# A change to a kernel

A Trainium2 kernel in raw Bass. Each change is traced through the code before it is run; then its result is given, and at the end why.

## The inputs

From the reference program:

~~~python
kernel_name = 'mk_recurrent_d1_jaxref_r8_2b962f'
~~~

The reference program's inputs, by name, type and shape:

~~~text
L0_attn_x: float32 [16, 256, 128]
L0_attn_wq: float32 [32, 4, 4]
L0_attn_wk: float32 [32, 4, 4]
L0_attn_wv: float32 [32, 4, 4]
L0_attn_wi: float32 [4, 384]
L0_attn_bi: float32 [4]
L0_attn_wf: float32 [4, 384]
L0_attn_bf: float32 [4]
L0_attn_ln_w: float32 [128]
L0_ffn_router_w: float32 [128, 8]
L0_ffn_router_b: float32 [8]
L0_ffn_w1: float32 [8, 128, 1024]
L0_ffn_b1: float32 [8, 1024]
L0_ffn_w2: float32 [8, 512, 128]
L0_ffn_b2: float32 [8, 128]
~~~

## The kernel

This version passes the check below. Parts that the changes do not touch are left out, as marked.

~~~python
from contextlib import ExitStack
import concourse.bass as bass
from concourse import mybir
F32 = mybir.dt.float32
F32R = mybir.dt.float32r
BF16 = mybir.dt.bfloat16
I32 = mybir.dt.int32
ALU = mybir.AluOpType
ACT = mybir.ActivationFunctionType
AX = mybir.AxisListType
P = 128
def mlstm_moe_block(nc, x, wq, wk, wv, wi, bi, wf, bf, ln_w, router_w, router_b, w1, b1, w2, b2, out):
    B, S, D = x.shape
    NTOK = B * S
    T = NTOK // P
    NH = bi.shape[0]
    DH = D // NH
    DA = DH + 1
    E = w1.shape[0]
    H2 = w1.shape[2]
    HID = H2 // 2
    HC = HID // P
    R = B * NH
    NBLK = T + E - 1
    NX = 4
    CH = 3
    assert NBLK % CH == 0 and S == 2 * P and D == P and R == 64
    NCH = NBLK // CH
    XG = 4
# ... lines 30 to 39 stand in the diff
    BIG = 3.0e38
    xs_dram = nc.dram_tensor("xs_sorted", (NBLK * P, D), F32).ap()
    ys_dram = nc.dram_tensor("ys_sorted", (NBLK * P, D), F32).ap()
    x_t = x.rearrange("b (k p) d -> p (b k) d", p=P)
    out_t = out.rearrange("b (k p) d -> p (b k) d", p=P)
    ctx = ExitStack()
    with ctx:
        def sb(name, shape, dt=F32):
            return ctx.enter_context(nc.sbuf_tensor(name, shape, dt))
        def sem(name):
            return ctx.enter_context(nc.semaphore(name))
        x_sb = sb("x_sb", [P, T, D])
        xn = sb("xn", [P, T, D])
        yg = xn
        xnT = sb("xnT", [P, NTOK])
        u_all = sb("u_all", [P, T, NH, DA])
        w1_sb = sb("w1_sb", [P, E * H2])
# ... lines 57 to 63 left out
        zeros = sb("zeros", [P, S])
# ... lines 65 to 69 left out
        blk_start = sb("blk_start", [P, NBLK])
        row_i = sb("row_i", [P, 1], I32)
        row_m = sb("row_m", [P, 1], I32)
        row_e = sb("row_e", [P, 1])
        nat = sb("nat", [P, 3, 4])
# ... lines 75 to 78 left out
        gates_raw = sb("gates_raw", [2 * NH, 3 * D])
        gates_w = sb("gates_w", [2 * NH, D])
        gate_cols = sb("gate_cols", [P, GW + P])
        gate_bias = sb("gate_bias", [1, 2 * R])
        rw_sb = sb("rw_sb", [P, E])
        rb_sb = sb("rb_sb", [P, E])
        gamma = sb("gamma", [P, D])
        b_parts = sb("b_parts", [P, H2 + D], BF16)
        stats = sb("stats", [P, T, 6])
        mv = sb("mv", [P, T, 2])
        NR = 64
        veps = sb("veps", [P, NR])
# ... lines 91 to 94 left out
        rstd = sb("rstd", [P, T])
        nmr = sb("nmr", [P, T])
# ... lines 97 to 99 left out
        oh = sb("oh", [P, E, T], BF16)
        cnt = sb("cnt", [P, E, T])
        csum = sb("csum", [P, E, T])
        pos3 = sb("pos3", [P, E, T])
        ecount = sb("ecount", [P, E])
        ecount_i = sb("ecount_i", [P, E], I32)
        epad_i = sb("epad_i", [P, E], I32)
        epad = sb("epad", [P, E])
        eend = sb("eend", [P, E])
        edelta = sb("edelta", [P, E])
        posf = sb("posf", [P, T])
        pos = sb("pos", [P, T], I32)
        bcmp = sb("bcmp", [P, NBLK, E])
        bexp = sb("bexp", [P, NBLK])
        bexp_i = sb("bexp_i", [P, NBLK], I32)
        bhot = sb("bhot", [P, NBLK], BF16)
        bhot_x = sb("bhot_x", [P, NBLK, P], BF16)
        ig = sb("ig", [R, S])
        fg = sb("fg", [R, S])
        ga = sb("ga", [R, S])
        gb = sb("gb", [R, S])
        gc = sb("gc", [R, S])
        lf = sb("lf", [R, S])
        fsum = sb("fsum", [R, S])
        gg = sb("gg", [R, S])
        mm = sb("mm", [R, S])
        nm = sb("nm", [R, S])
        nm2 = sb("nm2", [P, S], F32R)
        eo_row = sb("eo_row", [R, P])
        w_row = sb("w_row", [R, P])
        fl_row = sb("fl_row", [R, S])
        tm = sb("tm", [P, 6, R])
# ... lines 132 to 141 left out
        sq = cm[:, 1, :, :, :].rearrange("p k h s -> p (k h s)").rearrange("p (t h d) -> p t h d", t=GT, h=NH)
        ssum = sb("ssum", [P, GT * NH])
        den = sb("den", [P, GT * NH])
        rden = sb("rden", [P, GT * NH])
        coef = sb("coef", [P, GT * NH])
        xsT = sb("xsT", [P, 2, P])
# ... lines 148 to 160 stand in the diff
        s_w2 = sem("s_w2")
        s_chain = sem("s_chain")
        s_nat = sem("s_nat")
        s_wT = sem("s_wT")
        s_wbd = sem("s_wbd")
        s_gw = sem("s_gw")
        s_xn = sem("s_xn")
        s_xT = sem("s_xT")
        s_xTe = sem("s_xTe")
        s_lg = sem("s_lg")
        s_gp = sem("s_gp")
        s_oh = sem("s_oh")
        s_cnt = sem("s_cnt")
        s_pos = sem("s_pos")
        s_scat = sem("s_scat")
        s_bexp = sem("s_bexp")
        s_bhot = sem("s_bhot")
        s_abs = sem("s_abs")
        s_u = sem("s_u")
        s_w = sem("s_w")
        s_ln = sem("s_ln")
        s_mm = sem("s_mm")
        s_rows = sem("s_rows")
# ... lines 184 to 199 left out
        s_oe = sem("s_oe")
# ... lines 201 to 212 left out
        s_yg = [sem(f"s_yg{i}") for i in range(NG)]
        s_norm = sem("s_norm")
        s_yt = sem("s_yt")
        s_fin = sem("s_fin")
        s_out = sem("s_out")
        NSMALL = 12
        block = ctx.enter_context(nc.Block())
        @block.sync
# ... lines 221 to 246 stand in the diff
                             ys_sb[:, c % 2, :, :]).then_inc(s_yst[c % 2], 16)
            sp.wait_ge(s_scat, 16 * T)
            for c in range(NCH):
                if c >= NX:
                    sp.wait_ge(s_xsp, (c - NX + 1) * CH)
                sp.dma_start(xs_sb[:, c % NX, :, :],
                             xs_dram[c * CH * P:(c + 1) * CH * P, :].rearrange("(n p) d -> p n d", p=P)).then_inc(s_xs[c % NX], 16)
                if c >= NX - 1:
# ... lines 255 to 263 stand in the diff
            pool.memset(zeros[:, :], 0.0).then_inc(s_zero, 1)
            pool.memset(ident[:, :], 0.0).then_inc(s_const, 1)
            pool.memset(block4[:, :], 1.0).then_inc(s_const, 1)
# ... lines 267 to 273 left out
            pool.affine_select(out=b4, in_=b4, compare_op=ALU.is_ge, fill=0.0,
                               base=0, pattern=[[-4, P // 4], [0, 4]], channel_multiplier=1).then_inc(s_const, 1)
            pool.affine_select(out=head_mask[:, :, :], in_=head_mask[:, :, :], compare_op=ALU.is_ge, fill=0.0,
                               base=0, pattern=[[-DH, NH], [0, DA]], channel_multiplier=1).then_inc(s_const, 1)
            pool.affine_select(out=pick_f[:, :], in_=pick_f[:, :], compare_op=ALU.not_equal, fill=1.0,
                               base=0, pattern=[[-1, R]], channel_multiplier=1).then_inc(s_const, 1)
# ... lines 280 to 284 left out
            pool.affine_select(out=head_mask[:, :, :], in_=head_mask[:, :, :], compare_op=ALU.is_ge, fill=0.0,
                               base=DH - 1, pattern=[[DH, NH], [0, DA]], channel_multiplier=-1).then_inc(s_const, 1)
            pool.affine_select(out=pick_f[:, :], in_=pick_f[:, :], compare_op=ALU.not_equal, fill=1.0,
                               base=-R, pattern=[[-1, R]], channel_multiplier=1).then_inc(s_const, 1)
# ... lines 289 to 291 left out
                      allow_small_or_imprecise_dtypes=True).then_inc(s_const, 1)
            pool.iota(blk_start[:, :], [[P, NBLK]], base=0, channel_multiplier=0,
                      allow_small_or_imprecise_dtypes=True).then_inc(s_const, 1)
# ... lines 295 to 305 stand in the diff
                if b >= 2:
                    pool.wait_ge(s_stp, b - 1)
                pool.tensor_tensor(vw[:, b % 2, :, :], va[:, b % 2, 0, :, :],
                                   tm[:, 3, NH * b:NH * (b + 1)].unsqueeze(2).to_broadcast([P, NH, DA]),
                                   ALU.mult).then_inc(s_vw, 1)
                for k in range(2):
                    pool.wait_ge(s_dm, 2 * b + k + 1)
                    d = dm[:, b % 2, k, :, :]
                    pool.affine_select(out=d, in_=d, compare_op=ALU.is_ge, fill=0.0, base=0,
# ... lines 315 to 344 stand in the diff
                    act.wait_ge(s_o, b - 1)
                act.activation(kT[:, b % 2, :], bank[0][:, S:2 * S], ACT.Copy)
                for h in range(NH):
                    hs = slice(h * DH, (h + 1) * DH)
                    act.activation(qm[hs, b % 2, h, :], bank[0][hs, 0:S], ACT.Copy)
                act.activation(q1[:, b % 2, :], bank[0][:, P:S], ACT.Copy).then_inc(s_qke, 1)
            def decay(b):
# ... lines 352 to 355 left out
                for k in range(2):
                    for h in range(NH):
                        src = bank[2 + h // 2][:, (h % 2) * S + k * P:(h % 2) * S + (k + 1) * P]
# ... lines 359 to 373 stand in the diff
                    act.wait_ge(s_uu, j - 1)
                act.activation(th[:, j % 2, :], bank[2 * (j % 2) + 1][:, :], ACT.Tanh, scale=0.5).then_inc(s_th, 1)
            def prodT(j):
# ... lines 377 to 379 left out
                act.activation(uT[:, j % 2, :, :], bank[5][:, :], ACT.Copy, scale=0.5).then_inc(s_ute, 1)
            for j in range(NBLK + 1):
                if j < NBLK:
# ... lines 383 to 392 stand in the diff
            def link(ins):
                chain[0] += 1
                ins.then_inc(s_chain, 1)
                dve.wait_ge(s_chain, chain[0])
            def rsqrt(v, n):
                a, b, y, y2 = ra[:, 0:n], rb_[:, 0:n], ry[:, 0:n], ry2[:, 0:n]
                link(dve.tensor_scalar(a.bitcast(I32), v.bitcast(I32), 1, None, ALU.logical_shift_right))
                link(dve.tensor_scalar(y.bitcast(I32), a.bitcast(I32), -1.0, float(0x5F3759DF), ALU.mult, ALU.add))
                for _ in range(3):
                    link(dve.tensor_tensor(a, y, y, ALU.mult))
                    link(dve.scalar_tensor_tensor(b, a, -0.5, v, ALU.mult, ALU.mult))
                    link(dve.scalar_tensor_tensor(y2, b, 1.5, y, ALU.add, ALU.mult))
                    y, y2 = y2, y
                return y
            for g in range(LG):
                for t in range(g * TL, (g + 1) * TL):
                    if t % TG == 0:
                        dve.wait_ge(s_x[t // TG], 16)
                    last = dve.bn_stats(stats[:, t, :], x_sb[:, t, :])
                link(last)
                for t in range(g * TL, (g + 1) * TL):
                    last = dve.bn_aggr(mv[:, t, :], stats[:, t, :])
                link(last)
                gs = slice(g * TL, (g + 1) * TL)
# ... lines 417 to 424 stand in the diff
                    dve.wait_ge(s_small, 16 * NSMALL)
                    dve.wait_ge(s_const, 18)
                    for n in range(3):
                        dve.tensor_tensor(natbd[:, n, :].rearrange("p (g i) -> p g i", i=4),
                                          block4[:, :].rearrange("p (g i) -> p g i", i=4),
                                          nat[:, n, :].unsqueeze(1).to_broadcast([P, P // 4, 4]),
                                          ALU.mult).then_inc(s_nat, 1)
                    link(dve.tensor_tensor(gates_w[:, :], gates_raw[:, 0:D], gates_raw[:, D:2 * D], ALU.add))
                    dve.tensor_tensor(gates_raw[:, 0:D], gates_w[:, :], gates_raw[:, 2 * D:3 * D], ALU.add).then_inc(s_nat, 1)
                    dve.memset(gate_cols[:, :], 0.0).then_inc(s_chain, 1)
                    chain[0] += 1
                    dve.tensor_copy(pick[:, :], pick_f[:, :]).then_inc(s_nat, 1)
                    dve.tensor_scalar(gamma[:, :], gamma[:, :], 1.0, None, ALU.add).then_inc(s_chain, 1)
# ... lines 438 to 440 left out
                    dve.wait_ge(s_chain, chain[0])
                    dve.tensor_copy(row_e[:, :], row_m[:, :]).then_inc(s_chain, 1)
# ... lines 443 to 463 stand in the diff
            link(dve.tensor_reduce(rmax[:, :], lg[:, :, :], AX.X, ALU.max))
            link(dve.tensor_tensor(r1[:, :, :], lg[:, :, :], rmax[:, :].unsqueeze(2).to_broadcast([P, T, E]), ALU.is_equal))
            link(dve.tensor_tensor(lg[:, :, :], r1[:, :, :], desc8[:, :].unsqueeze(1).to_broadcast([P, T, E]), ALU.mult))
# ... lines 467 to 515 stand in the diff
            dve.wait_ge(s_tmp, 1)
# ... lines 517 to 522 stand in the diff
                    dve.wait_ge(s_o, b - 1)
                    dve.wait_ge(s_vw, b - 1)
                dve.tensor_copy(va[:, b % 2, :, :, 0:DH],
                                bank[1][:, :].rearrange("p (k h d) -> p k h d", k=2, d=DH)[:, :, 0:NH, :]).then_inc(s_ve, 1)
                dve.tensor_copy(kt[:, b % 2, :], bank[1][:, P:2 * P]).then_inc(s_ve2, 1)
            def scores(b):
                for k in range(2):
# ... lines 530 to 533 left out
                    dve.tensor_tensor(cm[:, b % 2, k, :, :], dm[:, b % 2, k, :, :],
                                      bank[4 + k][:, :].rearrange("p (h s) -> p h s", h=NH), ALU.mult).then_inc(s_cm, 1)
            def state(b):
# ... lines 537 to 539 left out
                dve.tensor_tensor(st[:, b % 2, :, :], head_mask[:, :, :],
                                  bank[6][:, 0:NH * DA].rearrange("p (h d) -> p h d", h=NH), ALU.mult).then_inc(s_st, 1)
            def outputs(b):
                dve.wait_ge(s_o, b + 1)
                hd = "p (h d) -> p h d"
                n = NH * DA
                dve.tensor_copy(u_all[:, 2 * b, :, :], bank[7][:, 0:n].rearrange(hd, h=NH))
                link(dve.tensor_tensor(ot[:, :, :], bank[7][:, 2 * n:3 * n].rearrange(hd, h=NH),
                                       tm[:, 2, NH * b:NH * (b + 1)].unsqueeze(2).to_broadcast([P, NH, DA]), ALU.mult))
                dve.tensor_tensor(u_all[:, 2 * b + 1, :, :], ot[:, :, :], bank[7][:, n:2 * n].rearrange(hd, h=NH),
                                  ALU.add).then_inc(s_oe, 1)
            def attention(b0, b1_):
                evac_v(b0)
                for b in range(b0, b1_):
                    state(b)
                    scores(b)
# ... lines 556 to 587 stand in the diff
                if j >= 2:
                    dve.wait_ge(s_h, j - 1)
                dve.tensor_copy(xsT[:, j % 2, :], bank[4][:, 0:P]).then_inc(s_xse, 1)
            def product(j):
# ... lines 592 to 594 left out
                dve.scalar_tensor_tensor(uu[:, j % 2, :], th[:, j % 2, :], 1.0, bank[2 * (j % 2)][:, :],
                                         ALU.add, ALU.mult).then_inc(s_uu, 1)
            def evac_y(j):
                dve.wait_ge(s_yp, j + 1)
# ... lines 599 to 605 stand in the diff
                    evac_xs(j + 1)
                if j < NBLK:
# ... lines 608 to 630 stand in the diff
                    last = pe.transpose(bank[q % 2][:, i * P:(i + 1) * P], xn[:, 4 * q + i, :], ident[:, :])
                last.then_inc(s_xT, 1)
            def logits(q):
                pe.wait_ge(s_xTe, q + 1)
                for t in range(4 * q, 4 * q + 4):
                    last = pe.matmul(bank[2][:, t * E:(t + 1) * E], xnT[:, t * P:(t + 1) * P], rw_sb[:, :],
# ... lines 637 to 639 left out
            def gates(b):
                pe.matmul(bank[6][:, 0:S], gate_cols[:, GW - NH * b:GW - NH * b + P], xnT[:, b * S:(b + 1) * S],
                          start=(b == 0), stop=False)
            pe.wait_ge(s_const, 18)
            for q in range(T // 4):
                transposes(q)
                if q == 0:
                    pe.wait_ge(s_nat, 5)
                    for n in range(3):
                        pe.transpose(bank[4][:, n * P:(n + 1) * P], natbd[:, n, :], ident[:, :])
# ... lines 650 to 665 stand in the diff
                last = pe.transpose(bank[7][:, n * R:(n + 1) * R], v, idr)
            last.then_inc(s_tmp, 1)
            def project(b):
                xb = xnT[:, b * S:(b + 1) * S]
                if b >= 1:
                    pe.wait_ge(s_qke, b)
                pe.matmul(bank[0][:, 0:S], wbd[:, 0, :], xb, start=True, stop=True)
                pe.matmul(bank[0][:, S:2 * S], wvk[:, 1, :], xb, start=True, stop=True).then_inc(s_qkp, 1)
# ... lines 674 to 677 left out
                pe.matmul(bank[1][:, 2 * P:3 * P], xnT[:, b * S + P:(b + 1) * S], wvk[:, 0, :], start=True, stop=True).then_inc(s_vp, 1)
# ... lines 679 to 685 left out
            def attention(b0, b1_):
                project(b0)
                for b in range(b0, b1_):
                    pe.wait_ge(s_qke, b + 1)
                    if b >= 1:
                        pe.wait_ge(s_cm, 2 * b)
                    for k in range(2):
                        pe.matmul(bank[4 + k][:, :], kT[:, b % 2, k * P:(k + 1) * P],
                                  qm[:, b % 2, :, k * P:(k + 1) * P], start=True, stop=True).then_inc(s_sc, 1)
                    pe.wait_ge(s_vw, b + 1)
                    pe.wait_ge(s_ve2, b + 1)
                    if b >= 1:
                        pe.wait_ge(s_st, b)
                    pe.matmul(bank[6][:, 0:NH * DA], kt[:, b % 2, :],
                              vw[:, b % 2, :, :].rearrange("p h d -> p (h d)"), start=True, stop=True).then_inc(s_stp, 1)
                    if b + 1 < b1_:
                        project(b + 1)
                    if b >= 1:
                        pe.wait_ge(s_oe, b)
                    n = NH * DA
                    for k in range(2):
                        pe.wait_ge(s_cm, 2 * b + k + 1)
                        for h in range(NH):
                            pe.matmul(bank[7][:, k * n + h * DA:k * n + (h + 1) * DA], cm[:, b % 2, k, h, :],
                                      va[:, b % 2, k, h, :], start=True, stop=True)
                    pe.wait_ge(s_st, b + 1)
                    pe.matmul(bank[7][:, 2 * n:3 * n], q1[:, b % 2, :],
                              st[:, b % 2, :, :].rearrange("p h d -> p (h d)"), start=True, stop=True).then_inc(s_o, 1)
# ... lines 714 to 737 left out
            def down(j, e2):
# ... lines 739 to 741 left out
                yb = bank[6][:, 0:D]
                pe.matmul(yb, bhot_x[:, j, :], b_parts[:, H2:H2 + D], start=True, stop=False)
                for c in range(HC):
                    last = pe.matmul(yb, uT[:, j % 2, c, :], w2_sb[:, bass.ds(e2 + c * D, D)],
                                     start=False, stop=(c == HC - 1))
# ... lines 747 to 752 stand in the diff
            for j in range(NBLK + 2):
                if j + 1 < NBLK:
                    rowsT(j + 1)
                if j < NBLK:
                    e = pe.value_load(bexp_i[0:1, j:j + 1], min_val=0, max_val=E - 1)
                    hidden(j, e * H2)
                if 1 <= j <= NBLK:
                    productT(j - 1)
                if j >= 2:
                    e = pe.value_load(bexp_i[0:1, j - 2:j - 1], min_val=0, max_val=E - 1)
# ... lines 763 to 782 left out
~~~

## The check

Each version is built for the chip and then run in the instruction-level simulator with its race detector on. The run must end, and the outputs must be finite and agree with the reference within bounds. A version can fail by a data race, a semaphore race, a deadlock, NaN or inf, wrong values, a read of memory that it has not written, or a refusal by the build. The simulator fills memory that was never written with NaN and refuses most reads of bytes that still belong to an earlier tile.

## Change 1, to the kernel above

~~~diff
--- before.py
+++ after.py
@@ -30,10 +30,10 @@
     TG = T // XG
     LG = 2
     TL = T // LG
-    BA = 8
-    BG = 4
-    NG = B // BG
-    GT = 2 * BG
+    BA = 9
+    GROUPS = [(0, 4), (4, 4), (8, 4), (12, 2), (14, 2)]
+    NG = len(GROUPS)
+    GT = 8
     EPS_LN = 1e-5
     EPS_N = 1e-8
     GW = R - NH
@@ -148,13 +148,17 @@
         th = dm[:, 0, :, :, :].rearrange("p k h s -> p k (h s)")
         uT = dm[:, 1, :, :, :]
         uu = cm[:, 0, :, :, :].rearrange("p k h s -> p k (h s)")
-        yt = w1_sb[:, 0:T * D].rearrange("p (g t d) -> p g t d", g=NG, d=D)
+        yt = w1_sb[:, 0:T * D].rearrange("p (t d) -> p t d", d=D)
         b_f = dm[0:E, :, :, :, :].rearrange("p a k h s -> p (a k h s)")[:, 0:H2 + D]
         b_r = cm[0:E, :, :, :, :].rearrange("p a k h s -> p (a k h s)")[:, 0:H2 + D]
         bank = [ctx.enter_context(nc.psum_tensor(f"bank{i}", [P, 512], F32)) for i in range(8)]
         s_x = [sem(f"s_x{i}") for i in range(XG)]
         s_small = sem("s_small")
         s_const = sem("s_const")
+        s_bp = sem("s_bp")
+        s_xna = sem("s_xna")
+        s_rs = sem("s_rs")
+        s_ig = sem("s_ig")
         s_zero = sem("s_zero")
         s_fill = sem("s_fill")
         s_w1 = sem("s_w1")
@@ -221,26 +225,13 @@
         def _(sp):
             for i in range(XG):
                 sp.dma_start(x_sb[:, i * TG:(i + 1) * TG, :], x_t[:, i * TG:(i + 1) * TG, :]).then_inc(s_x[i], 16)
-                if i == 0:
-                    for n, w in enumerate((wq, wk, wv)):
-                        sp.dma_start(nat[:, n, :], w.rearrange("h o i -> (h o) i")).then_inc(s_small, 16)
-                    sp.dma_start(rw_sb[:, :], router_w).then_inc(s_small, 16)
-                    sp.dma_start(rb_sb[:, :], router_b.partition_broadcast(P)).then_inc(s_small, 16)
-                    sp.dma_start(gates_raw[0:NH, :], wi).then_inc(s_small, 16)
-                    sp.dma_start(gates_raw[NH:2 * NH, :], wf).then_inc(s_small, 16)
-                    for n, v in enumerate((bi, bf)):
-                        sp.dma_start(gate_bias[0:1, n * R:(n + 1) * R].rearrange("p (b h) -> p b h", h=NH),
-                                     v.partition_broadcast(B).unsqueeze(0)).then_inc(s_small, 16)
-                    sp.dma_start(gamma[:, :], ln_w.partition_broadcast(P)).then_inc(s_small, 16)
-                    sp.dma_start(b_f[:, 0:H2], b1).then_inc(s_small, 16)
-                    sp.dma_start(b_f[:, H2:H2 + D], b2).then_inc(s_small, 16)
-            sp.wait_ge(s_zero, 1)
-            sp.dma_start(xs_dram.rearrange("(n p) d -> p n d", p=P),
-                         zeros[:, 0:D].unsqueeze(1).to_broadcast([P, NBLK, D])).then_inc(s_fill, 16)
             for e in range(E):
                 sp.dma_start(w1_sb[:, e * H2:(e + 1) * H2], w1[e]).then_inc(s_w1, 16)
             sp.dma_start(w2_sb[:, :].rearrange("p (e c d) -> p e c d", e=E, c=HC),
                          w2.rearrange("e (c p) d -> p e c d", p=P)).then_inc(s_w2, 16)
+            sp.wait_ge(s_zero, 1)
+            sp.dma_start(xs_dram.rearrange("(n p) d -> p n d", p=P),
+                         zeros[:, 0:D].unsqueeze(1).to_broadcast([P, NBLK, D])).then_inc(s_fill, 16)
             def store(c):
                 sp.wait_ge(s_ye, CH * (c + 1))
                 sp.dma_start(ys_dram[c * CH * P:(c + 1) * CH * P, :].rearrange("(n p) d -> p n d", p=P),
@@ -255,9 +246,10 @@
                     store(c - NX + 1)
             for c in range(NCH - NX + 1, NCH):
                 store(c)
-            for g in range(NG):
+            for g, (b0, nb) in enumerate(GROUPS):
+                ts = slice(2 * b0, 2 * (b0 + nb))
                 sp.wait_ge(s_fin, g + 1)
-                sp.dma_start(out_t[:, g * GT:(g + 1) * GT, :], yt[:, g, :, :]).then_inc(s_out, 16)
+                sp.dma_start(out_t[:, ts, :], yt[:, ts, :]).then_inc(s_out, 16)
             sp.wait_ge(s_out, 16 * NG)
         @block.gpsimd
         def _(pool):
@@ -295,11 +287,21 @@
             pool.iota(row_i[:, :], [[0, 1]], base=0, channel_multiplier=1).then_inc(s_const, 1)
             pool.memset(va[:, :, :, :, DH:DA], 1.0).then_inc(s_ones, 1)
             pool.memset(qm[:, :, :, :], 0.0).then_inc(s_ones, 1)
-            pool.wait_ge(s_fill, 16)
-            pool.wait_ge(s_pos, 1)
-            for t in range(T):
-                pool.indirect_dma_start(xs_dram, bass.IndirectOffsetOnAxis(ap=pos[:, t:t + 1], axis=0),
-                                        xn[:, t, :], None).then_inc(s_scat, 16)
+            pool.wait_ge(s_small, 16 * NSMALL)
+            pool.memset(b_parts[:, :], 0.0).then_inc(s_bp, 1)
+            pool.wait_ge(s_bp, 1)
+            pool.tensor_copy(b_parts[0:E, :], b_f).then_inc(s_bp, 1)
+            pool.wait_ge(s_bp, 2)
+            pool.tensor_tensor(b_r, b_f, b_parts[0:E, :], ALU.subtract).then_inc(s_bp, 1)
+            pool.wait_ge(s_bp, 3)
+            pool.tensor_copy(b_parts[32:32 + E, :], b_r).then_inc(s_bp, 1)
+            pool.wait_ge(s_bp, 4)
+            pool.tensor_copy(b_f, b_parts[32:32 + E, :]).then_inc(s_bp, 1)
+            pool.wait_ge(s_bp, 5)
+            pool.tensor_tensor(b_r, b_r, b_f, ALU.subtract).then_inc(s_bp, 1)
+            pool.wait_ge(s_bp, 6)
+            pool.tensor_copy(b_parts[64:64 + E, :], b_r).then_inc(s_bp, 1)
+            pool.wait_ge(s_bp, 7)
             def batch_masks(b):
                 pool.wait_ge(s_ve, b + 1)
                 pool.wait_ge(s_tm, 1)
@@ -315,30 +317,61 @@
                                        pattern=[[0, NH], [1, P]], channel_multiplier=-1).then_inc(s_dsel, 1)
             for b in range(BA):
                 batch_masks(b)
+                if b == 0:
+                    pool.wait_ge(s_fill, 16)
+                    pool.wait_ge(s_pos, 1)
+                else:
+                    for t in range((b - 1) * T // (BA - 1), b * T // (BA - 1)):
+                        pool.indirect_dma_start(xs_dram, bass.IndirectOffsetOnAxis(ap=pos[:, t:t + 1], axis=0),
+                                                xn[:, t, :], None).then_inc(s_scat, 16)
+            batch_masks(BA)
             pool.wait_ge(s_yst[0], 16 * ((NCH + 1) // 2))
             pool.wait_ge(s_yst[1], 16 * (NCH // 2))
-            per = T // (B - BA)
             for b in range(BA, B):
-                for t in range((b - BA) * per, (b - BA + 1) * per):
+                for t in range((b - BA) * T // (B - BA), (b - BA + 1) * T // (B - BA)):
+                    g = [2 * b0 <= t < 2 * (b0 + nb) for b0, nb in GROUPS].index(True)
                     pool.indirect_dma_start(yg[:, t, :], None, ys_dram,
                                             bass.IndirectOffsetOnAxis(ap=pos[:, t:t + 1], axis=0))\
-                        .then_inc(s_yg[t // GT], 16)
-                batch_masks(b)
+                        .then_inc(s_yg[g], 16)
+                if b + 1 < B:
+                    batch_masks(b + 1)
         @block.scalar
         def _(act):
-            for q in range(T // 4):
-                act.wait_ge(s_xT, q + 1)
-                act.activation(xnT[:, q * 512:(q + 1) * 512], bank[q % 2][:, :], ACT.Copy).then_inc(s_xTe, 1)
+            for n, w in enumerate((wq, wk, wv)):
+                act.dma_start(nat[:, n, :], w.rearrange("h o i -> (h o) i")).then_inc(s_small, 16)
+            act.dma_start(rw_sb[:, :], router_w).then_inc(s_small, 16)
+            act.dma_start(gates_raw[0:NH, :], wi).then_inc(s_small, 16)
+            act.dma_start(gates_raw[NH:2 * NH, :], wf).then_inc(s_small, 16)
+            for n, v in enumerate((bf, bi)):
+                act.dma_start(gate_bias[0:1, n * R:(n + 1) * R].rearrange("p (b h) -> p b h", h=NH),
+                              v.partition_broadcast(B).unsqueeze(0)).then_inc(s_small, 16)
+            act.dma_start(rb_sb[:, :], router_b.partition_broadcast(P)).then_inc(s_small, 16)
+            act.dma_start(gamma[:, :], ln_w.partition_broadcast(P)).then_inc(s_small, 16)
+            act.dma_start(b_f[:, 0:H2], b1).then_inc(s_small, 16)
+            act.dma_start(b_f[:, H2:H2 + D], b2).then_inc(s_small, 16)
+            for g in range(LG):
+                act.wait_ge(s_rs, g + 1)
+                for t in range(g * TL + 1, (g + 1) * TL, 2):
+                    act.activation(xn[:, t, :], x_sb[:, t, :], ACT.Identity, scale=rstd[:, t:t + 1],
+                                   bias=nmr[:, t:t + 1]).then_inc(s_xna, 1)
+                    if t % 4 == 3 and t // 4 >= 1:
+                        q = t // 4 - 1
+                        act.wait_ge(s_xT, q + 1)
+                        act.activation(xnT[:, q * 512:(q + 1) * 512], bank[q % 2][:, :], ACT.Copy).then_inc(s_xTe, 1)
+            q = T // 4 - 1
+            act.wait_ge(s_xT, q + 1)
+            act.activation(xnT[:, q * 512:(q + 1) * 512], bank[q % 2][:, :], ACT.Copy).then_inc(s_xTe, 1)
+            act.wait_ge(s_gp, 1)
+            act.activation(ga[:, :], bank[6][0:R, 0:S], ACT.Abs).then_inc(s_abs, 1)
             act.wait_ge(s_abs, 1)
             act.activation(gb[:, :], ga[:, :], ACT.Exp, scale=-1.0).then_inc(s_u, 1)
+            act.activation(ig[:, :], bank[6][R:2 * R, 0:S], ACT.Copy).then_inc(s_ig, 1)
             act.wait_ge(s_w, 1)
             act.activation(lf[:, :], gc[:, :], ACT.Ln).then_inc(s_ln, 1)
-            act.wait_ge(s_mm, 1)
+            act.wait_ge(s_mm, 2)
+            act.activation(w_row[:, :], gg[:, 0:P], ACT.Exp, bias=nm[:, P - 1:P]).then_inc(s_rows, 1)
             act.activation(eo_row[:, :], mm[:, P:S], ACT.Exp, scale=-1.0, bias=mm[:, P - 1:P]).then_inc(s_rows, 1)
-            act.activation(w_row[:, :], gg[:, 0:P], ACT.Exp, bias=nm[:, P - 1:P]).then_inc(s_rows, 1)
             act.activation(fl_row[:, :], ga[:, :], ACT.Exp, scale=-1.0).then_inc(s_rows, 1)
-            act.wait_ge(s_bhot, 1)
-            act.activation(bhot_x[:, :, :], bhot[:, :].unsqueeze(2).to_broadcast([P, NBLK, P]), ACT.Copy).then_inc(s_bexp, 1)
             def evac_qk(b):
                 act.wait_ge(s_qkp, b + 1)
                 if b >= 2:
@@ -359,15 +392,20 @@
                         last = act.activation(dm[:, b % 2, k, h, :], src, ACT.Exp,
                                               bias=tm[:, k, NH * b + h:NH * b + h + 1])
                     last.then_inc(s_dm, 1)
-            def attention(b0, b1_):
+            def attention(b0, b1_, finish={}):
                 evac_qk(b0)
                 decay(b0)
                 for b in range(b0, b1_):
                     if b + 1 < b1_:
                         evac_qk(b + 1)
                         decay(b + 1)
+                    if b in finish:
+                        tanh_y(finish[b])
             act.wait_ge(s_ones, 2)
+            act.wait_ge(s_bp, 7)
             attention(0, BA)
+            act.wait_ge(s_bhot, 1)
+            act.activation(bhot_x[:, :, :], bhot[:, :].unsqueeze(2).to_broadcast([P, NBLK, P]), ACT.Copy).then_inc(s_bexp, 1)
             def glu(j):
                 act.wait_ge(s_h, j + 1)
                 if j >= 2:
@@ -383,10 +421,14 @@
                     glu(j)
                 if j >= 1:
                     prodT(j - 1)
-            attention(BA, B)
-            for g in range(NG):
-                act.wait_ge(s_yg[g], 16 * GT)
-                act.activation(yt[:, g, :, :], yg[:, g * GT:(g + 1) * GT, :], ACT.Tanh, scale=0.5).then_inc(s_yt, 1)
+            def tanh_y(g):
+                b0, nb = GROUPS[g]
+                ts = slice(2 * b0, 2 * (b0 + nb))
+                act.wait_ge(s_yg[g], 16 * 2 * nb)
+                act.activation(yt[:, ts, :], yg[:, ts, :], ACT.Tanh, scale=0.5).then_inc(s_yt, 1)
+            attention(BA, B, {11: 0, 13: 1, 15: 2})
+            for g in range(3, NG):
+                tanh_y(g)
         @block.vector
         def _(dve):
             chain = [0]
@@ -417,8 +459,9 @@
                 link(dve.tensor_scalar(veps[:, 0:TL], mv[:, gs, 1], EPS_LN, None, ALU.add))
                 y = rsqrt(veps[:, 0:TL], TL)
                 link(dve.tensor_copy(rstd[:, gs], y))
-                link(dve.scalar_tensor_tensor(nmr[:, gs], mv[:, gs, 0], -1.0, rstd[:, gs], ALU.mult, ALU.mult))
-                for t in range(g * TL, (g + 1) * TL):
+                dve.scalar_tensor_tensor(nmr[:, gs], mv[:, gs, 0], -1.0, rstd[:, gs], ALU.mult, ALU.mult).then_inc(s_rs, 1)
+                dve.wait_ge(s_rs, g + 1)
+                for t in range(g * TL, (g + 1) * TL, 2):
                     dve.tensor_scalar(xn[:, t, :], x_sb[:, t, :], rstd[:, t:t + 1], nmr[:, t:t + 1],
                                       ALU.mult, ALU.add).then_inc(s_xn, 1)
                 if g == 0:
@@ -443,21 +486,14 @@
                     chain[0] += 1
                     dve.wait_ge(s_wT, 1)
                     link(dve.tensor_copy(wbd[:, :, :], bank[4][:, 0:3 * P].rearrange("p (n m) -> p n m", n=3)))
-                    link(dve.tensor_copy(gate_cols[:, GW:GW + NH], bank[4][:, 3 * P:3 * P + NH]))
-                    link(dve.tensor_copy(gate_cols[:, GW + R:GW + R + NH], bank[4][:, 3 * P + NH:3 * P + 2 * NH]))
+                    link(dve.tensor_copy(gate_cols[:, GW + R:GW + R + NH], bank[4][:, 3 * P:3 * P + NH]))
+                    link(dve.tensor_copy(gate_cols[:, GW:GW + NH], bank[4][:, 3 * P + NH:3 * P + 2 * NH]))
                     link(dve.tensor_scalar(wvk[:, 1, :], wbd[:, 1, :], float(DH) ** -0.5, None, ALU.mult))
                     link(dve.tensor_reduce(vmean[:, :], wbd[:, 2, :].rearrange("p (h d) -> p h d", h=NH), AX.X, ALU.add))
                     link(dve.tensor_scalar(vmean[:, :], vmean[:, :], -1.0 / DH, None, ALU.mult))
                     dve.tensor_tensor(wvk[:, 0, :].rearrange("p (h d) -> p h d", h=NH),
                                       wbd[:, 2, :].rearrange("p (h d) -> p h d", h=NH),
                                       vmean[:, :].unsqueeze(2).to_broadcast([P, NH, DH]), ALU.add).then_inc(s_wbd, 1)
-            link(dve.memset(b_parts[:, :], 0.0))
-            link(dve.tensor_copy(b_parts[0:E, :], b_f[:, :]))
-            link(dve.tensor_tensor(b_r[:, :], b_f[:, :], b_parts[0:E, :], ALU.subtract))
-            link(dve.tensor_copy(b_parts[32:32 + E, :], b_r[:, :]))
-            link(dve.tensor_copy(b_f[:, :], b_parts[32:32 + E, :]))
-            link(dve.tensor_tensor(b_r[:, :], b_r[:, :], b_f[:, :], ALU.subtract))
-            link(dve.tensor_copy(b_parts[64:64 + E, :], b_r[:, :]))
             dve.wait_ge(s_lg, 1)
             link(dve.tensor_tensor(lg[:, :, :], bank[2][:, 0:T * E].rearrange("p (t e) -> p t e", e=E),
                                    rb_sb[:, :].unsqueeze(1).to_broadcast([P, T, E]), ALU.add))
@@ -467,49 +503,21 @@
             link(dve.tensor_reduce(rmax[:, :], lg[:, :, :], AX.X, ALU.max))
             dve.tensor_tensor(oh[:, :, :].rearrange("p e t -> p t e"), rmax[:, :].unsqueeze(2).to_broadcast([P, T, E]),
                               desc8[:, :].unsqueeze(1).to_broadcast([P, T, E]), ALU.is_equal).then_inc(s_oh, 1)
+            dve.wait_ge(s_u, 1)
+            link(dve.tensor_scalar(gc[:, :], gb[:, :], 1.0, None, ALU.add))
+            dve.scalar_tensor_tensor(gb[:, :], gc[:, :], -1.0, gb[:, :], ALU.add, ALU.subtract).then_inc(s_w, 1)
             dve.wait_ge(s_cnt, 1)
             link(dve.tensor_copy(cnt[:, :, :], bank[3][:, 0:E * T].rearrange("p (e t) -> p e t", e=E)))
-            flat = "p e t -> p (e t)"
-            link(dve.tensor_tensor_scan(csum[:, :, :].rearrange(flat), cnt[:, :, :].rearrange(flat),
-                                        zeros[:, 0:E * T], 0.0, ALU.add, ALU.add))
-            link(dve.tensor_reduce(ecount[:, :], cnt[:, :, :], AX.X, ALU.add))
-            link(dve.tensor_scalar(ecount_i[:, :], ecount[:, :], float(P - 1), None, ALU.add))
-            link(dve.tensor_scalar(epad_i[:, :], ecount_i[:, :], 7, 7, ALU.logical_shift_right, ALU.logical_shift_left))
-            link(dve.tensor_copy(epad[:, :], epad_i[:, :]))
-            link(dve.tensor_tensor_scan(eend[:, :], epad[:, :], zeros[:, 0:E], 0.0, ALU.add, ALU.add))
-            link(dve.tensor_tensor(edelta[:, :], eend[:, :], epad[:, :], ALU.subtract))
-            link(dve.tensor_tensor(edelta[:, :], edelta[:, :], csum[:, :, T - 1], ALU.subtract))
-            link(dve.tensor_tensor(edelta[:, :], edelta[:, :], ecount[:, :], ALU.add))
-            link(dve.tensor_tensor(csum[:, :, :], csum[:, :, :], cnt[:, :, :], ALU.subtract))
-            link(dve.tensor_tensor(csum[:, :, :], csum[:, :, :], edelta[:, :].unsqueeze(2).to_broadcast([P, E, T]), ALU.add))
-            link(dve.tensor_tensor(pos3[:, :, :], csum[:, :, :], bank[3][:, E * T:2 * E * T].rearrange("p (e t) -> p e t", e=E), ALU.add))
-            link(dve.tensor_tensor(pos3[:, :, :], pos3[:, :, :], oh[:, :, :], ALU.mult))
-            link(dve.tensor_reduce(posf[:, :], pos3[:, :, :].rearrange("p e t -> p t e"), AX.X, ALU.add))
-            dve.tensor_copy(pos[:, :], posf[:, :]).then_inc(s_pos, 1)
-            link(dve.tensor_tensor(bcmp[:, :, :], blk_start[:, :].unsqueeze(2).to_broadcast([P, NBLK, E]),
-                                   eend[:, :].unsqueeze(1).to_broadcast([P, NBLK, E]), ALU.is_ge))
-            link(dve.tensor_reduce(bexp[:, :], bcmp[:, :, :], AX.X, ALU.add))
-            link(dve.tensor_scalar(bexp[:, :], bexp[:, :], float(E - 1), None, ALU.min))
-            link(dve.tensor_copy(bexp_i[:, :], bexp[:, :]))
-            dve.tensor_scalar(bhot[:, :], bexp[:, :], row_e[:, :], None, ALU.is_equal).then_inc(s_bhot, 1)
-            dve.wait_ge(s_gp, 1)
-            link(dve.tensor_copy(ig[:, :], bank[6][0:R, 0:S]))
-            link(dve.tensor_copy(fg[:, :], bank[6][R:2 * R, 0:S]))
-            link(dve.tensor_scalar(gb[:, :], fg[:, :], -1.0, None, ALU.mult))
-            dve.tensor_tensor(ga[:, :], fg[:, :], gb[:, :], ALU.max).then_inc(s_abs, 1)
-            dve.wait_ge(s_u, 1)
-            link(dve.tensor_scalar(gc[:, :], gb[:, :], 1.0, None, ALU.add))
-            dve.scalar_tensor_tensor(ga[:, :], gc[:, :], -1.0, gb[:, :], ALU.add, ALU.subtract).then_inc(s_w, 1)
+            link(dve.tensor_copy(pos3[:, :, :], bank[3][:, E * T:2 * E * T].rearrange("p (e t) -> p e t", e=E)))
             dve.wait_ge(s_ln, 1)
             dve.wait_ge(s_w, 1)
-            link(dve.reciprocal(gb[:, :], gc[:, :]))
-            link(dve.tensor_tensor(gb[:, :], ga[:, :], gb[:, :], ALU.mult))
-            link(dve.tensor_tensor(gc[:, :], lf[:, :], gb[:, :], ALU.subtract))
-            link(dve.scalar_tensor_tensor(lf[:, :], fg[:, :], 0.0, gc[:, :], ALU.min, ALU.subtract))
+            link(dve.tensor_tensor(gc[:, :], gb[:, :], lf[:, :], ALU.subtract))
+            link(dve.scalar_tensor_tensor(lf[:, :], bank[6][0:R, 0:S], 0.0, gc[:, :], ALU.min, ALU.add))
             link(dve.tensor_tensor_scan(fsum[:, :], lf[:, :], zeros[0:R, :], 0.0, ALU.add, ALU.add))
+            dve.wait_ge(s_ig, 1)
             link(dve.tensor_tensor(gg[:, :], ig[:, :], fsum[:, :], ALU.subtract))
             link(dve.tensor_tensor_scan(mm[:, :], gg[:, :], gg[:, :], -BIG, ALU.max, ALU.max))
-            link(dve.tensor_tensor(ga[:, :], fsum[:, :], mm[:, :], ALU.add))
+            dve.tensor_tensor(ga[:, :], fsum[:, :], mm[:, :], ALU.add).then_inc(s_mm, 1)
             link(dve.tensor_scalar(nm[:, :], mm[:, :], -1.0, None, ALU.mult))
             link(dve.tensor_copy(nm2[0:R, :], nm[:, :]))
             dve.tensor_tensor(nm2[R:2 * R, :], nm[:, :], nm2[0:R, :].bitcast(F32), ALU.subtract).then_inc(s_mm, 1)
@@ -517,6 +525,34 @@
             dve.tensor_copy(tm[:, :, :], bank[7][:, 0:6 * R].rearrange("p (n r) -> p n r", n=6)).then_inc(s_tm, 1)
             dve.wait_ge(s_tm, 1)
             dve.wait_ge(s_ones, 2)
+            dve.wait_ge(s_bp, 7)
+            def routing(part):
+                flat = "p e t -> p (e t)"
+                if part == 0:
+                    link(dve.tensor_tensor_scan(csum[:, :, :].rearrange(flat), cnt[:, :, :].rearrange(flat),
+                                                zeros[:, 0:E * T], 0.0, ALU.add, ALU.add))
+                    link(dve.tensor_reduce(ecount[:, :], cnt[:, :, :], AX.X, ALU.add))
+                if part == 1:
+                    link(dve.tensor_scalar(ecount_i[:, :], ecount[:, :], float(P - 1), None, ALU.add))
+                    link(dve.tensor_scalar(epad_i[:, :], ecount_i[:, :], 7, 7, ALU.logical_shift_right, ALU.logical_shift_left))
+                    link(dve.tensor_copy(epad[:, :], epad_i[:, :]))
+                    link(dve.tensor_tensor_scan(eend[:, :], epad[:, :], zeros[:, 0:E], 0.0, ALU.add, ALU.add))
+                    link(dve.tensor_tensor(edelta[:, :], eend[:, :], epad[:, :], ALU.subtract))
+                    link(dve.tensor_tensor(edelta[:, :], edelta[:, :], csum[:, :, T - 1], ALU.subtract))
+                    link(dve.tensor_tensor(edelta[:, :], edelta[:, :], ecount[:, :], ALU.add))
+                    link(dve.tensor_tensor(csum[:, :, :], csum[:, :, :], cnt[:, :, :], ALU.subtract))
+                    link(dve.tensor_tensor(csum[:, :, :], csum[:, :, :], edelta[:, :].unsqueeze(2).to_broadcast([P, E, T]), ALU.add))
+                    link(dve.tensor_tensor(pos3[:, :, :], pos3[:, :, :], csum[:, :, :], ALU.add))
+                    link(dve.tensor_tensor(pos3[:, :, :], pos3[:, :, :], oh[:, :, :], ALU.mult))
+                    link(dve.tensor_reduce(posf[:, :], pos3[:, :, :].rearrange("p e t -> p t e"), AX.X, ALU.add))
+                    dve.tensor_copy(pos[:, :], posf[:, :]).then_inc(s_pos, 1)
+                if part == 2:
+                    link(dve.tensor_tensor(bcmp[:, :, :], blk_start[:, :].unsqueeze(2).to_broadcast([P, NBLK, E]),
+                                           eend[:, :].unsqueeze(1).to_broadcast([P, NBLK, E]), ALU.is_ge))
+                    link(dve.tensor_reduce(bexp[:, :], bcmp[:, :, :], AX.X, ALU.add))
+                    link(dve.tensor_scalar(bexp[:, :], bexp[:, :], float(E - 1), None, ALU.min))
+                    link(dve.tensor_copy(bexp_i[:, :], bexp[:, :]))
+                    dve.tensor_scalar(bhot[:, :], bexp[:, :], row_e[:, :], None, ALU.is_equal).then_inc(s_bhot, 1)
             def evac_v(b):
                 dve.wait_ge(s_vp, b + 1)
                 if b >= 2:
@@ -556,32 +592,55 @@
                     if b + 1 < b1_:
                         evac_v(b + 1)
                     outputs(b)
-            def normalise(g):
-                ts = slice(g * GT, (g + 1) * GT)
-                uv = u_all[:, ts, :, 0:DH]
-                n = GT * NH
-                dve.wait_ge(s_oe, BG * (g + 1))
-                link(dve.tensor_tensor(sq[:, :, :, :], uv, uv, ALU.mult))
-                link(dve.tensor_reduce(ssum[:, :], sq[:, :, :, :], AX.X, ALU.add))
-                rs = u_all[:, ts, :, DH]
-                dn = den[:, :].rearrange("p (t h) -> p t h", h=NH)
-                rd = rden[:, :].rearrange("p (t h) -> p t h", h=NH)
-                link(dve.tensor_scalar(rd, rs, -1.0, None, ALU.mult))
-                link(dve.tensor_tensor(dn, rd, rs, ALU.max))
-                fl = tm[:, 4:6, g * BG * NH:(g + 1) * BG * NH].rearrange("p k (b h) -> p b k h", h=NH)
-                link(dve.tensor_tensor(den[:, :].rearrange("p (b k h) -> p b k h", k=2, h=NH),
-                                       den[:, :].rearrange("p (b k h) -> p b k h", k=2, h=NH), fl, ALU.max))
-                link(dve.tensor_scalar(den[:, :], den[:, :], EPS_N, None, ALU.add))
-                link(dve.reciprocal(rden[:, :], den[:, :]))
-                link(dve.scalar_tensor_tensor(ssum[:, :], ssum[:, :], 1.0 / DH, rden[:, :], ALU.mult, ALU.mult))
-                link(dve.tensor_tensor(ssum[:, :], ssum[:, :], rden[:, :], ALU.mult))
-                link(dve.tensor_scalar(veps[:, 0:n], ssum[:, :], EPS_LN, None, ALU.add))
-                y = rsqrt(veps[:, 0:n], n)
-                link(dve.scalar_tensor_tensor(coef[:, :], y, 0.5, rden[:, :], ALU.mult, ALU.mult))
-                link(dve.tensor_tensor(sq[:, :, :, :], uv,
-                                       coef[:, :].rearrange("p (t h) -> p t h", h=NH).unsqueeze(3).to_broadcast([P, GT, NH, DH]), ALU.mult))
-                link(dve.tensor_tensor(uv, sq[:, :, :, :],
-                                       gamma[:, :].rearrange("p (h d) -> p h d", h=NH).unsqueeze(1).to_broadcast([P, GT, NH, DH]), ALU.mult))
+                    if b in (0, 1, 2):
+                        routing(b)
+                    for step, g, part in {11: [("n", 2, 0), ("n", 2, 1), ("f", 0, 0)], 12: [("n", 2, 2), ("n", 2, 3)],
+                                          13: [("n", 3, 0), ("n", 3, 1), ("f", 1, 0)],
+                                          14: [("n", 3, 2), ("n", 3, 3)]}.get(b, []):
+                        if step == "n":
+                            normalise(g, part)
+                        else:
+                            finish(g)
+            def normalise(g, part):
+                b0, nb = GROUPS[g]
+                nt = 2 * nb
+                n = nt * NH
+                uv = u_all[:, 2 * b0:2 * b0 + nt, :, 0:DH]
+                rs = u_all[:, 2 * b0:2 * b0 + nt, :, DH]
+                dn = den[:, 0:n].rearrange("p (t h) -> p t h", h=NH)
+                rd = rden[:, 0:n].rearrange("p (t h) -> p t h", h=NH)
+                if part == 0:
+                    dve.wait_ge(s_oe, b0 + nb)
+                    link(dve.tensor_tensor(sq[:, 0:nt, :, :], uv, uv, ALU.mult))
+                    link(dve.tensor_reduce(ssum[:, 0:n], sq[:, 0:nt, :, :], AX.X, ALU.add))
+                if part == 1:
+                    link(dve.tensor_scalar(rd, rs, -1.0, None, ALU.mult))
+                    link(dve.tensor_tensor(dn, rd, rs, ALU.max))
+                    fl = tm[:, 4:6, b0 * NH:(b0 + nb) * NH].rearrange("p k (b h) -> p b k h", h=NH)
+                    d4 = den[:, 0:n].rearrange("p (b k h) -> p b k h", k=2, h=NH)
+                    link(dve.tensor_tensor(d4, d4, fl, ALU.max))
+                    link(dve.tensor_scalar(den[:, 0:n], den[:, 0:n], EPS_N, None, ALU.add))
+                    link(dve.reciprocal(rden[:, 0:n], den[:, 0:n]))
+                    link(dve.scalar_tensor_tensor(ssum[:, 0:n], ssum[:, 0:n], 1.0 / DH, rden[:, 0:n], ALU.mult, ALU.mult))
+                    link(dve.tensor_tensor(ssum[:, 0:n], ssum[:, 0:n], rden[:, 0:n], ALU.mult))
+                    link(dve.tensor_scalar(veps[:, 0:n], ssum[:, 0:n], EPS_LN, None, ALU.add))
+                if part == 2:
+                    y = rsqrt(veps[:, 0:n], n)
+                    link(dve.scalar_tensor_tensor(coef[:, 0:n], y, 0.5, rden[:, 0:n], ALU.mult, ALU.mult))
+                if part == 3:
+                    link(dve.tensor_tensor(sq[:, 0:nt, :, :], uv,
+                                           coef[:, 0:n].rearrange("p (t h) -> p t h", h=NH).unsqueeze(3).to_broadcast([P, nt, NH, DH]), ALU.mult))
+                    link(dve.tensor_tensor(uv, sq[:, 0:nt, :, :],
+                                           gamma[:, :].rearrange("p (h d) -> p h d", h=NH).unsqueeze(1).to_broadcast([P, nt, NH, DH]), ALU.mult))
+            def finish(g):
+                b0, nb = GROUPS[g]
+                ts = slice(2 * b0, 2 * (b0 + nb))
+                y = yt[:, ts, :]
+                hd = "p t (h d) -> p t h d"
+                dve.wait_ge(s_yt, g + 1)
+                link(dve.scalar_tensor_tensor(y, y, 1.0, yg[:, ts, :], ALU.add, ALU.mult))
+                link(dve.tensor_tensor(y.rearrange(hd, h=NH), y.rearrange(hd, h=NH), u_all[:, ts, :, 0:DH], ALU.mult))
+                dve.tensor_tensor(y, y, x_sb[:, ts, :], ALU.add).then_inc(s_fin, 1)
             attention(0, BA)
             def evac_xs(j):
                 dve.wait_ge(s_xsp, j + 1)
@@ -599,7 +658,6 @@
                 if j >= 2 * CH and j % CH == 0:
                     dve.wait_ge(s_yst[j // CH % 2], 16 * (j // CH // 2))
                 dve.tensor_copy(ys_sb[:, (j // CH) % 2, j % CH, :], bank[6][:, 0:D]).then_inc(s_ye, 1)
-            NA = BA // BG
             evac_xs(0)
             for j in range(NBLK + 2):
                 if j + 1 < NBLK:
@@ -608,23 +666,18 @@
                     product(j)
                 if j >= 2:
                     evac_y(j - 2)
-                if j in (6, 16):
-                    normalise((j - 6) // 10)
+                if 4 <= j < 20 and j % 2 == 0:
+                    normalise((j - 4) // 8, (j - 4) // 2 % 4)
             attention(BA, B)
-            for g in range(NG):
-                if g >= NA:
-                    normalise(g)
-                ts = slice(g * GT, (g + 1) * GT)
-                y = yt[:, g, :, :]
-                dve.wait_ge(s_yt, g + 1)
-                link(dve.scalar_tensor_tensor(y, y, 1.0, yg[:, ts, :], ALU.add, ALU.mult))
-                hd = "p t (h d) -> p t h d"
-                link(dve.tensor_tensor(y.rearrange(hd, h=NH), y.rearrange(hd, h=NH), u_all[:, ts, :, 0:DH], ALU.mult))
-                dve.tensor_tensor(y, y, x_sb[:, ts, :], ALU.add).then_inc(s_fin, 1)
+            for part in range(4):
+                normalise(4, part)
+            for g in range(2, NG):
+                finish(g)
         @block.tensor
         def _(pe):
             def transposes(q):
-                pe.wait_ge(s_xn, 4 * (q + 1))
+                pe.wait_ge(s_xn, 2 * (q + 1))
+                pe.wait_ge(s_xna, 2 * (q + 1))
                 if q >= 2:
                     pe.wait_ge(s_xTe, q - 1)
                 for i in range(4):
@@ -650,16 +703,22 @@
                     pe.transpose(bank[4][:, 3 * P:3 * P + 2 * NH], gates_raw[:, 0:D], ident[0:2 * NH, 0:2 * NH]).then_inc(s_wT, 1)
                 if q >= 1:
                     logits(q - 1)
+                if q == T // 8:
+                    pe.wait_ge(s_wbd, 1)
+                    for b in range(2 * q):
+                        gates(b)
+                elif q > T // 8:
+                    gates(2 * q - 2)
+                    gates(2 * q - 1)
             logits(T // 4 - 1)
-            pe.wait_ge(s_wbd, 1)
-            for b in range(B):
-                gates(b)
+            gates(B - 2)
+            gates(B - 1)
             pe.matmul(bank[6][:, 0:S], gate_bias[0:1, :], onesrow[0:1, :], start=False, stop=True).then_inc(s_gp, 1)
             pe.wait_ge(s_oh, 1)
             ohf = oh[:, :, :].rearrange("p e t -> p (e t)")
             pe.matmul(bank[3][:, 0:E * T], ones_bf[:, :], ohf, start=True, stop=True)
             pe.matmul(bank[3][:, E * T:2 * E * T], tril[:, :], ohf, start=True, stop=True).then_inc(s_cnt, 1)
-            pe.wait_ge(s_mm, 1)
+            pe.wait_ge(s_mm, 2)
             pe.wait_ge(s_rows, 3)
             idr = ident[0:R, 0:R]
             for n, v in enumerate((gg[:, 0:P], gg[:, P:S], eo_row[:, :], w_row[:, :], fl_row[:, 0:P], fl_row[:, P:S])):
@@ -747,6 +806,7 @@
                 last.then_inc(s_yp, 1)
             pe.wait_ge(s_w1, 16 * E)
             pe.wait_ge(s_w2, 16)
+            pe.wait_ge(s_bp, 7)
             pe.wait_ge(s_bexp, 1)
             experts = []
             rowsT(0)
~~~

### Trace

1. The hunks, in order.
 - Constants: BA 8→9; GROUPS replaces BG, and NG becomes `len(GROUPS)`; GT is fixed at 8.
 - `yt` becomes [P, T, D]; new semaphores s_bp, s_xna, s_rs, s_ig.
 - SP: the small loads leave its queue, and the xs_dram zero fill moves behind the w1 and w2 loads. The output stores go by GROUPS.
 - Pool: builds b_parts. The scatters move into the mask loop, behind the s_fill and s_pos waits; the gathers are re-split.
 - ACT: issues the small loads, writes the odd xn tiles, runs Abs from bank 6 and the `ig` copy. bhot_x moves behind attention, and tanh_y goes inside it.
 - DVE: even xn tiles only, gate rows swapped, shorter log-sigmoid, routing split into three parts inside attention, normalise split into four.
 - PE: s_xn and s_xna counts, gates interleaved, s_mm raised to 2, an s_bp wait.

2. Shapes. R = 64 and S = 256. DA = DH + 1, with B·NH = 64 and groups that end at batch 16, gives B = 16, NH = 4, T = 32, TL = 16. bank[3] holds 2·E·T columns, so E = 8 fits 512; NBLK = 39 is then divisible by 3.

3. Small loads. `s_small` counts 3 + 1 + 2 + 2 + 1 + 1 + 2 = 12 transfers, equal to NSMALL. They sit first on the ACT queue, with no wait before them. Closed.

4. LayerNorm split. Can ACT and PE block each other? ACT takes t = 1, 3, 5, 7, then waits `s_xT` 1. PE `transposes(0)` needs `s_xn` 2 and `s_xna` 2, which t = 0, 2 and t = 1, 3 supply. At t = 11 ACT waits `s_xT` 2, which needs xna 4, already given. At t = 19 it waits `s_xT` 4, which needs xna 8 from group 0 and `s_xTe` 2. At t = 31 it waits for q = 6; q = 7 follows the loop. rstd is linked and nmr increments s_rs before either engine reads it. No cycle there.

5. Gates. At q = 4 PE has run `logits(3)`, hence `s_xTe` ≥ 4, and runs gates 0 to 7, which are xnT columns 0 to 2047, quads 0 to 3. At q = 7 it runs gates 12 and 13, quad 6, covered by `logits(6)`. After `logits(7)` come gates 14 and 15. start is set only for b = 0. The row swap is matched: bf goes to the first R bias columns, and wi to `GW + R`. Consistent.

6. Log-sigmoid. `gb` becomes (gc − 1) − u, then gc = gb − ln, then min(f, 0) + gc; leaving out the division by 1 + u touches only a rounding term. DVE reads bank[6][0:R] after s_ln, and the only ACT read of the other rows precedes Ln on the same strict FIFO queue and lies in other quadrants; the Trainium skill's PSUM page allows different quadrants at once. `ga` is rewritten after `s_u` 1, by which time ACT has read it, and fl_row waits `s_mm` 2. Each operand is legal: only one PSUM tensor in the instruction.

7. b_parts on Pool. The page on the GPSIMD engine says consecutive Pool instructions are no barrier between cores. Does the cross-partition copy from rows 0.. to rows 32.. have its wait? Each step waits on the previous s_bp value, 1 to 7. All operands are in SBUF. dm and cm are first reused by ACT and DVE after `wait_ge(s_bp, 7)`, and PE waits too. The aliasing closes.

8. Scatter loop. Trips: b = 0 runs
 `batch_masks(b)` then `pool.wait_ge(s_fill, 16)` and `pool.wait_ge(s_pos, 1)`;
 b = 1 to 8 each scatter 4 tiles, 32 in all, as `16 * T` needs. s_fill depends only on s_zero and on SP's queue, so it arrives. What increments s_pos? The old block is removed; the only increment left is
 `dve.tensor_copy(pos[:, :], posf[:, :]).then_inc(s_pos, 1)`, inside `if part == 1:` of routing.

9. Where does DVE call part 1? In attention: `outputs(b)` and then `if b in (0, 1, 2): routing(b)`. So `routing(0)` makes csum and ecount only, and `routing(1)` comes after `outputs(1)`. Can `outputs(1)` finish while Pool waits at the end of its b = 0 trip?
 - `outputs(1)` begins with `dve.wait_ge(s_o, b + 1)`, so s_o must be 2.
 - PE raises s_o to 2 at the end of its b = 1 trip. Earlier in that trip stands `pe.wait_ge(s_vw, b + 1)`, which is s_vw ≥ 2.
 - s_vw is incremented by Pool in batch_masks, `ALU.mult).then_inc(s_vw, 1)`, once per call. After `batch_masks(0)` its value is 1.
 - The second increment is in `batch_masks(1)`, on Pool's queue behind `pool.wait_ge(s_pos, 1)`.

10. Could another order break this ring? PE's b = 0 trip finishes with s_vw 1, so s_o reaches 1, `outputs(0)` and `routing(0)` run, and DVE enters b = 1. From there Pool holds at s_pos 0, PE at s_vw 1 and DVE no later than s_o 1. Each engine's stream is sequential, and no line outside it gives s_pos or s_vw; the left-out lines of batch_masks precede or follow printed ones within the same call and cannot place `batch_masks(1)` ahead. The ring is DVE → PE → Pool → DVE, on every schedule.

11. Remaining places, briefly. Gathers for b = 9 to 15 cover t from 0 to 31 through b·32//7, and s_yg totals per group match `16 * 2 * nb`. normalise calls at j = 4 to 18 cover groups 0 and 1, parts 0 to 3; `GROUPS` 0 and 1 end at batch 8, inside the first attention. `finish(2)` onward follows; s_fin counts 1 to 5 in order. No fault stands out before the ring.

12. Weighing. Nothing found in the operands points to a refusal, and the accesses traced before attention's second trip are ordered. The ring of step 9 is certain and is met at batch 1, before any scatter or expert work, so the run is expected to stall with Pool waiting for s_pos, PE for s_vw and DVE behind PE. The forecast is a deadlock.

Verdict before the run: it deadlocks (chance of passing: 3 in 100).

### Result

The version deadlocked.

~~~text
DeadlockException: Deadlock detected!
simulate(): machine quiescent with 6 timeline(s) still parked — deadlock:
  Core 0: PL waits for DVE, DVE waits for PE, PE waits for PL.
  Core 0: PL is stuck at I-183 (EventSemaphore, just before kernel.py:310): s_pos (Sem126) is 0 and must be >= 1. DVE I-1382 (TensorCopy, kernel.py:548) would add 1, but comes 23 instructions after I-1341, where DVE is stuck.
  Core 0: DVE is stuck at I-1341 (TensorTensor, kernel.py:576): s_stp (Sem149) is 1 and must be >= 2. PE I-2451 (Matmult, kernel.py:758) would add 1, but comes 1 instruction after I-2450, where PE is stuck; 14 more instructions would add to it.
  Core 0: PE is stuck at I-2450 (EventSemaphore, just before kernel.py:758): s_vw (Sem143) is 1 and must be >= 2. PL I-184 (TensorTensor, kernel.py:310) would add 1, but comes 1 instruction after I-183, where PL is stuck; 14 more instructions would add to it.
  Core 0: SP is stuck at I-68 (DMACopy, kernel.py:243): s_scat (Sem127) is 0 and must be >= 512. PL I-191 (DMACopy, kernel.py:325) would add 16, but comes 5 instructions after I-183, where PL is stuck; 31 more instructions would add to it.
  Core 0: ACT is stuck at I-591 (EventSemaphore, just before kernel.py:379): s_qkp (Sem138) is 2 and must be >= 3. PE I-2454 (Matmult, kernel.py:732) would add 1, but comes 3 instructions after I-2450, where PE is stuck; 13 more instructions would add to it.
~~~

## Trying a fix

Step 9 found this ring. PL I-183 is the s_pos wait at 0; DVE I-1341 needs s_stp 2, just ahead of the s_o wait named there; PE I-2450 needs s_vw 2. The repair must let batch_masks(1) precede the s_pos wait.

~~~diff
--- before.py
+++ after.py
@@ -318,8 +318,8 @@
             for b in range(BA):
                 batch_masks(b)
-                if b == 0:
+                if b == 1:
                     pool.wait_ge(s_fill, 16)
                     pool.wait_ge(s_pos, 1)
-                else:
+                if b >= 1:
                     for t in range((b - 1) * T // (BA - 1), b * T // (BA - 1)):
                         pool.indirect_dma_start(xs_dram, bass.IndirectOffsetOnAxis(ap=pos[:, t:t + 1], axis=0),
~~~

With batch_masks(1) ahead of the waits, s_vw reaches 2, PE can raise s_o to 2, and DVE passes outputs(1) into routing(1), which gives s_pos. Trips 1 to 8 still scatter 32 tiles, so s_scat reaches 512. The remaining risk is a second fault in the expert loop or the later attention, neither yet reached; their printed waits trace cleanly, though left-out lines leave some doubt. Chance of passing: 85 in 100.

The patched version passed the check.

The run confirms that the ring is gone and that the left-out lines bring no second fault in the simulator; the patched version was not run on a chip. The patch cures the fault and gives up no part of the change. "just ahead" is loose: `scores(1)` and `evac_v(2)` stand between. "must" is false: calling `routing(1)` after `outputs(0)` would also break the ring.

## Why change 1 failed

The rule comes from the code: no wait may precede, on its own queue, work that its increment needs. The base kernel also had Pool wait for the positions before all masks, safely, because DVE computed `pos` before its `attention`. A chip would hang too: the Trainium skill's page on debugging hangs names unsatisfiable semaphore waits as a cause.

The trace in hindsight. Steps 8 to 10 decided it, and their ring holds. The message has DVE stopped earlier in its trip, in `state`; step 10's "no later than s_o 1" allows that, and the wait itself likely stands in the lines left out there. The counts hold on recount: 12 small loads, 7 `s_bp` increments, 4 tiles in each of 8 scatter trips.

Fitting 512 in step 2 only bounds E; E = 8 itself is given by the input shapes. Step 10's clause on left-out lines of `batch_masks` is false: the listing and the diff together print the whole function. Its conclusion, that `batch_masks(1)` cannot come ahead of the wait, stands. Step 11's `b·32//7` is wrong as written: the code's bound is `(b - BA) * T // (B - BA)`, which is (b − 9)·32//7. The pass of the patched version supports the way steps 3 to 7 and 11 closed their doubts, in the simulator only.

To carry over. When a producer is moved into a pipelined loop on one engine, check, for each wait on its semaphore, which later work of the waiting queue the producer needs at its new place, directly or through other engines. Here `routing(1)` needed `batch_masks(1)`, so a wait placed ahead of `batch_masks(1)` closed a cycle.
